# Front end reworked: XN layout split by key half, deeper layer-norm pipeline with buffers lent from V, K/V weights loaded in column halves, Wq moved into XN

A Trainium2 kernel in raw Bass for eight cores, reviewed for correctness before it was run.

## The reference

~~~python
import numpy as np
import jax
import jax.numpy as jnp
def _softmax(x, axis=-1):
    return jax.nn.softmax(x, axis=axis)
def _gelu(x):
    return jax.nn.gelu(x, approximate=True)
def _silu(x):
    return jax.nn.silu(x)
def _sigmoid(x):
    return jax.nn.sigmoid(x)
def _layernorm(x, axis=-1, eps=1e-5):
    m = jnp.mean(x, axis=axis, keepdims=True)
    v = jnp.var(x, axis=axis, keepdims=True)
    return (x - m) / jnp.sqrt(v + eps)
def _scatter_add(tgt, idx, src, axis=0):
    return tgt.at[idx].add(src)
def _segment_sum(src, seg, n):
    return jax.ops.segment_sum(src, seg, n)
kernel_name = 'mk_prb_d1_jaxref_1024_aeea22'
def setup_inputs(seed: int = 0):
    np.random.seed(seed)
    _w = jnp.asarray
    def _L0_attn_setup():
        import jax, jax.numpy as jnp
        import numpy as np
        NUM_HEADS = 16
        ENCODER_DIM = 1024
        HEAD_DIM = ENCODER_DIM // NUM_HEADS
        BATCH, SEQ_LEN = (2, 2048)
        def alibi_slopes(num_heads):
            x = (2.0 ** 8) ** (1.0 / num_heads)
            return jnp.asarray([1.0 / x ** (i + 1) for i in range(num_heads)], dtype=jnp.float32)
        key = jax.random.key(seed)
        ks = jax.random.split(key, 9)
        d = ENCODER_DIM
        s = 0.02
        return {'inputs': jax.random.normal(ks[0], (BATCH, SEQ_LEN, d), dtype=jnp.float32), 'Wq': jax.random.normal(ks[1], (d, d), dtype=jnp.float32) * s, 'bq': jax.random.normal(ks[2], (d,), dtype=jnp.float32) * s, 'Wk': jax.random.normal(ks[3], (d, d), dtype=jnp.float32) * s, 'bk': jax.random.normal(ks[4], (d,), dtype=jnp.float32) * s, 'Wv': jax.random.normal(ks[5], (d, d), dtype=jnp.float32) * s, 'bv': jax.random.normal(ks[6], (d,), dtype=jnp.float32) * s, 'Wo': jax.random.normal(ks[7], (d, d), dtype=jnp.float32) * s, 'bo': jax.random.normal(ks[8], (d,), dtype=jnp.float32) * s}
    _L0_attn_in = _L0_attn_setup()
    def _L0_ffn_setup():
        import jax, jax.numpy as jnp
        import numpy as np
        D_IN, D_HID = (1024, 4096)
        def _ternary(key, shape):
            return jax.random.randint(key, shape, -1, 2).astype(jnp.float32)
        def _tlin(x, w, s):
            return jnp.einsum('bsi,oi->bso', x, w) * s
        key = jax.random.key(seed)
        ks = jax.random.split(key, 12)
        inv = lambda fan: 1.0 / np.sqrt(fan).astype(np.float32)
        return {'x': jax.random.normal(ks[0], (4, 2048, D_IN), dtype=jnp.float32), 'w1_w': _ternary(ks[1], (D_HID, D_IN)), 'w1_s': jax.random.uniform(ks[2], (D_HID,), dtype=jnp.float32) * inv(D_IN), 'w2_w': _ternary(ks[3], (D_HID, D_IN)), 'w2_s': jax.random.uniform(ks[4], (D_HID,), dtype=jnp.float32) * inv(D_IN), 'h1_w': _ternary(ks[5], (D_HID, D_HID)), 'h1_s': jax.random.uniform(ks[6], (D_HID,), dtype=jnp.float32) * inv(D_HID), 'h2_w': _ternary(ks[7], (D_HID, D_HID)), 'h2_s': jax.random.uniform(ks[8], (D_HID,), dtype=jnp.float32) * inv(D_HID), 'w3_w': _ternary(ks[9], (D_IN, D_HID)), 'w3_s': jax.random.uniform(ks[10], (D_IN,), dtype=jnp.float32) * inv(D_HID)}
    _L0_ffn_in = _L0_ffn_setup()
    _d = {
        "L0_attn_inputs": _L0_attn_in["inputs"],
        "L0_attn_Wq": _L0_attn_in["Wq"],
        "L0_attn_bq": _L0_attn_in["bq"],
        "L0_attn_Wk": _L0_attn_in["Wk"],
        "L0_attn_bk": _L0_attn_in["bk"],
        "L0_attn_Wv": _L0_attn_in["Wv"],
        "L0_attn_bv": _L0_attn_in["bv"],
        "L0_attn_Wo": _L0_attn_in["Wo"],
        "L0_attn_bo": _L0_attn_in["bo"],
        "L0_ffn_w1_w": _L0_ffn_in["w1_w"],
        "L0_ffn_w1_s": _L0_ffn_in["w1_s"],
        "L0_ffn_w2_w": _L0_ffn_in["w2_w"],
        "L0_ffn_w2_s": _L0_ffn_in["w2_s"],
        "L0_ffn_h1_w": _L0_ffn_in["h1_w"],
        "L0_ffn_h1_s": _L0_ffn_in["h1_s"],
        "L0_ffn_h2_w": _L0_ffn_in["h2_w"],
        "L0_ffn_h2_s": _L0_ffn_in["h2_s"],
        "L0_ffn_w3_w": _L0_ffn_in["w3_w"],
        "L0_ffn_w3_s": _L0_ffn_in["w3_s"],
    }
    _x0 = _d["L0_attn_inputs"]
    _d["L0_attn_inputs"] = jax.random.normal(jax.random.fold_in(jax.random.key(seed), 1), (4, 4096, 1024), dtype=_x0.dtype)
    del _x0
    return _d
def reference(L0_attn_inputs, L0_attn_Wq, L0_attn_bq, L0_attn_Wk, L0_attn_bk, L0_attn_Wv, L0_attn_bv, L0_attn_Wo, L0_attn_bo, L0_ffn_w1_w, L0_ffn_w1_s, L0_ffn_w2_w, L0_ffn_w2_s, L0_ffn_h1_w, L0_ffn_h1_s, L0_ffn_h2_w, L0_ffn_h2_s, L0_ffn_w3_w, L0_ffn_w3_s):
    def _L0_attn_ref(inputs, Wq, bq, Wk, bk, Wv, bv, Wo, bo):
        import jax, jax.numpy as jnp
        import numpy as np
        NUM_HEADS = 16
        ENCODER_DIM = 1024
        HEAD_DIM = ENCODER_DIM // NUM_HEADS
        BATCH, SEQ_LEN = (2, 2048)
        def alibi_slopes(num_heads):
            x = (2.0 ** 8) ** (1.0 / num_heads)
            return jnp.asarray([1.0 / x ** (i + 1) for i in range(num_heads)], dtype=jnp.float32)
        B, S, E = inputs.shape
        H, D = (NUM_HEADS, E // NUM_HEADS)
        def split_heads(x):
            return x.reshape(B, S, H, D).transpose(0, 2, 1, 3)
        q = split_heads(inputs @ Wq + bq)
        k = split_heads(inputs @ Wk + bk)
        v = split_heads(inputs @ Wv + bv)
        pos = jnp.arange(S)
        rel = (pos[None, :] - pos[None, :].T).astype(jnp.float32)
        bias = alibi_slopes(H)[:, None, None] * rel
        scale = 1.0 / jnp.sqrt(jnp.asarray(D, dtype=q.dtype))
        scores = jnp.einsum('bhqd,bhkd->bhqk', q, k) * scale + bias[None]
        attn = jax.nn.softmax(scores, axis=-1)
        ctx = jnp.einsum('bhqk,bhkd->bhqd', attn, v)
        ctx = ctx.transpose(0, 2, 1, 3).reshape(B, S, E)
        return ctx @ Wo + bo
    def _L0_ffn_ref(x, w1_w, w1_s, w2_w, w2_s, h1_w, h1_s, h2_w, h2_s, w3_w, w3_s):
        import jax, jax.numpy as jnp
        import numpy as np
        D_IN, D_HID = (1024, 4096)
        def _ternary(key, shape):
            return jax.random.randint(key, shape, -1, 2).astype(jnp.float32)
        def _tlin(x, w, s):
            return jnp.einsum('bsi,oi->bso', x, w) * s
        h = jax.nn.silu(_tlin(x, w1_w, w1_s)) * _tlin(x, w2_w, w2_s)
        h = jax.nn.gelu(_tlin(h, h1_w, h1_s), approximate=False)
        h = jax.nn.gelu(_tlin(h, h2_w, h2_s), approximate=False)
        return _tlin(h, w3_w, w3_s)
    x = L0_attn_inputs
    xn = _layernorm(x, axis=-1)
    x = x + _L0_attn_ref(xn, L0_attn_Wq, L0_attn_bq, L0_attn_Wk, L0_attn_bk, L0_attn_Wv, L0_attn_bv, L0_attn_Wo, L0_attn_bo) + _L0_ffn_ref(xn, L0_ffn_w1_w, L0_ffn_w1_s, L0_ffn_w2_w, L0_ffn_w2_s, L0_ffn_h1_w, L0_ffn_h1_s, L0_ffn_h2_w, L0_ffn_h2_s, L0_ffn_w3_w, L0_ffn_w3_s)
    return x
~~~

## The kernel before

This version passed the check below.

~~~python
import math
from collections import deque
from contextlib import ExitStack
import numpy as np
import concourse.bass as bass
import concourse.mybir as mybir
from concourse.bass_utils import run_bass_kernel_spmd
F32 = mybir.dt.float32
BF16 = mybir.dt.bfloat16
AF = mybir.ActivationFunctionType
ALU = mybir.AluOpType
B, S, E, H, D = 4, 4096, 1024, 16, 64
DH, QC, NKT = 4096, 2048, 32
THRESH = 64.0
EPS = 1e-5
_xb = (2.0 ** 8) ** (1.0 / H)
SLOPES32 = [float(np.float32(1.0 / _xb ** (i + 1))) for i in range(H)]
def _kt0(h):
    lo = 3968.0 - THRESH / SLOPES32[h]
    return 0 if lo <= 0 else min(NKT - 1, int(math.ceil(lo / 128.0)))
KT0 = [_kt0(h) for h in range(H)]
NP = H // 2
PK0 = [min(KT0[2 * P], KT0[2 * P + 1]) for P in range(NP)]
P0 = [min(P for P in range(NP) if PK0[P] <= kt) for kt in range(NKT)]
KOFF = [sum(NKT - PK0[p] for p in range(P)) * 128 for P in range(NP)]
NPT = sum(NKT - k for k in PK0)
VOFF = [sum(NP - P0[k] for k in range(kt)) * 192 for kt in range(NKT)]
PAIR_ORDER = [7, 0, 6, 1, 5, 2, 4, 3]
BASE = 16512
XN_AT, V_AT, K_AT, Q_AT, TAB_AT = 0, 65536, 116224, 150016, 182784
DYN_AT = TAB_AT + 3840
RESERVE = 130
WHOLE = 1
class Eng:
    def __init__(self, sem):
        self.sem, self.n, self.q, self.passed = sem, 0, [], {}
    def wait(self, *toks):
        for t in toks:
            if t is None:
                continue
            sem, val = t
            if self.passed.get(sem.name, 0) < val:
                self.passed[sem.name] = val
                self.q.append(lambda e, s=sem, v=val: e.wait_ge(s, v))
    def do(self, fn):
        self.n += 1
        self.q.append(lambda e, f=fn, s=self.sem: f(e).then_inc(s, 1))
        return (self.sem, self.n)
    def raw(self, fn):
        self.q.append(fn)
    def dma(self, lane, out, src):
        lane.n += 16
        self.q.append(lambda e, s=lane.sem: e.dma_start(out, src).then_inc(s, 16))
        return (lane.sem, lane.n)
    def run(self, e):
        for f in self.q:
            f(e)
class Lane:
    def __init__(self, sem):
        self.sem, self.n = sem, 0
    def tok(self):
        return (self.sem, self.n) if self.n else None
def build_nc():
    nc = bass.Bass("TRN2", target_bir_lowering=False)
    es = ExitStack()
    xk = nc.dram_tensor("xk", [NKT, 128, E], F32, kind="ExternalInput").ap()
    xT = nc.dram_tensor("xT", [8, 128, QC], F32, kind="ExternalInput").ap()
    WD = {n: nc.dram_tensor(n, [E, E], F32, kind="ExternalInput").ap() for n in ("Wq", "Wk", "Wv", "Wo")}
    cvec = nc.dram_tensor("cvec", [128, 200], F32, kind="ExternalInput").ap()
    w12 = nc.dram_tensor("w12", [32, 128, 2, 8, 128], F32, kind="ExternalInput").ap()
    h1sl = nc.dram_tensor("h1sl", [32, 128, 32, 128], F32, kind="ExternalInput").ap()
    h2sl = nc.dram_tensor("h2sl", [32, 128, 32, 128], F32, kind="ExternalInput").ap()
    w3sl = nc.dram_tensor("w3sl", [8, 128, 32, 128], F32, kind="ExternalInput").ap()
    out = nc.dram_tensor("out", [8, 128, QC], F32, kind="ExternalOutput").ap()
    h_d = nc.dram_tensor("h_d", [2, 128, 32, 1024], BF16, kind="Internal").ap()
    acc_d = nc.dram_tensor("acc_d", [8, 4, 128, 512], F32, kind="Internal").ap()
    nc.alloc_sbuf_tensor("arena", [128, 106368], BF16)
    def sb(name, shape, dt, at):
        return nc.alloc_sbuf_tensor_at(name, shape, dt, offset=BASE + at).ap()
    XN = sb("XN", [128, 2, 8, 2048], BF16, XN_AT)
    V = sb("V", [128, NPT * 192], BF16, V_AT)
    K = sb("K", [128, NPT * 128], BF16, K_AT)
    Q = sb("Q", [128, 8, 2048], BF16, Q_AT)
    Wk = sb("Wk", [128, 8, 1024], BF16, Q_AT)
    Wv = sb("Wv", [128, 8, 1024], BF16, Q_AT + 16384)
    cv = sb("cv", [128, 200], F32, TAB_AT)
    p2 = sb("p2", [128, 512], F32, TAB_AT + 800)
    ws = sb("ws", [128, 64], F32, TAB_AT + 2848)
    idb = sb("idb", [128, 128], BF16, TAB_AT + 3104)
    st = sb("st", [128, 2, 32], F32, TAB_AT + 3360)
    eps = sb("eps", [128, 1], F32, TAB_AT + 3616)
    xin = [sb(f"xin{i}", [128, 1024], F32, DYN_AT + 4096 * i) for i in range(3)]
    xnb = [sb(f"xnb{i}", [128, 1024], BF16, DYN_AT + 12288 + 2048 * i) for i in range(2)]
    idf = sb("idf", [128, 128], F32, DYN_AT + 24576)
    XV = [sb(f"XV{i}", [128, 8, 128], BF16, DYN_AT + 16384 + 2048 * i) for i in range(4)]
    Wq = sb("Wq", [128, 8, 1024], BF16, DYN_AT)
    eT = [sb(f"eT{i}", [128, 512], BF16, DYN_AT + 1024 * i) for i in range(6)]
    CT = [sb(f"CT{i}", [128, 512], F32, DYN_AT + 6144 + 4096 * i) for i in range(2)]
    DN = [sb(f"DN{i}", [128, 512], F32, DYN_AT + 8192 + 4096 * i) for i in range(2)]
    TH = [sb(f"TH{i}", [128, 512], F32, DYN_AT + 14336 + 2048 * i) for i in range(2)]
    HO = [sb(f"HO{i}", [128, 512], BF16, DYN_AT + 18432 + 1024 * i) for i in range(3)]
    AC = [sb(f"AC{i}", [128, 512], F32, DYN_AT + 21504 + 2048 * i) for i in range(2)]
    W12 = [sb(f"W12{i}", [128, 2, 8, 128], BF16, 32768 + 4096 * i) for i in range(4)]
    Wo = sb("Wo", [128, 8, 1024], BF16, 49152)
    HB = [sb("HBa", [128, 32, 1024], BF16, 65536), sb("HBb", [128, 32, 1024], BF16, 0)]
    WB = [sb(f"WB{i}", [128, 32, 128], BF16, 131072 + 8192 * i if i < 2 else Q_AT + 8192 * (i - 2))
          for i in range(6)]
    UO = [sb(f"UO{i}", [128, 512], F32, DYN_AT + 2048 * i) for i in range(3)]
    PS2 = [nc.alloc_psum_tensor(f"PS{i}", [128, 1024], F32).ap() for i in range(4)]
    BK = [PS2[i // 2][:, (i % 2) * 512:(i % 2 + 1) * 512] for i in range(8)]
    def sem(n):
        return es.enter_context(nc.semaphore(n))
    PE, ACT, DVE, POOL, SP = (Eng(sem(n)) for n in ("s_pe", "s_act", "s_dve", "s_pool", "s_sp"))
    def lanes(n, k):
        return [Lane(sem(f"{n}{i}")) for i in range(k)]
    l_x, l_c, l_wk, l_wv, l_wq, l_wo = (lanes("l_x", 3), lanes("l_c", 1)[0], lanes("l_wk", 4),
                                        lanes("l_wv", 4), lanes("l_wq", 1)[0], lanes("l_wo", 1)[0])
    l_w12, l_ho, l_xt, l_ac = lanes("l_w12", 4), lanes("l_ho", 3), lanes("l_xt", 2), lanes("l_ac", 2)
    l_hb, l_wb, l_ua, l_uo = lanes("l_hb", 8), lanes("l_wb", 6), lanes("l_ua", 3), lanes("l_uo", 3)
    bank_free = [None] * 8
    def mms(bank, cols, pieces, spread=None):
        o = BK[bank][:, 0:cols]
        if spread:
            o = o.rearrange("p (h m) -> p h m", h=spread)
        PE.wait(bank_free[bank])
        last = len(pieces) - 1
        for i, (l, r) in enumerate(pieces):
            f = lambda e, l=l, r=r, i=i: e.matmul(o, l, r, start=(i == 0), stop=(i == last))
            if i == last:
                return PE.do(f)
            PE.raw(f)
            yield
    t_cv = SP.dma(l_c, cv[:, :], cvec)
    for i in range(3):
        SP.dma(l_x[i], xin[i][:, :], xk[31 - i])
    for i in range(4):
        for W, nm, lw in ((Wk, "Wk", l_wk), (Wv, "Wv", l_wv)):
            POOL.dma(lw[i], W[:, 2 * i:2 * i + 2, :],
                     WD[nm][256 * i:256 * (i + 1), :].rearrange("(d p) j -> p d j", p=128))
    DVE.raw(lambda e: e.memset(eps[:, :], EPS))
    t_id = DVE.do(lambda e: e.memset(idf[:, :], 1.0))
    POOL.wait(t_id)
    t = POOL.do(lambda e: e.affine_select(idf[:, :], idf[:, :], [[-1, 128]], ALU.is_equal, 0.0,
                                          base=0, channel_multiplier=1))
    POOL.wait(t)
    t_idb = POOL.do(lambda e: e.tensor_copy(idb[:, :], idf[:, :]))
    one2 = float(np.frombuffer(np.uint32(0x3F803F80).tobytes(), np.float32)[0])
    ones = V.bitcast(F32).rearrange("p (t c) -> p t c", c=96)[:, :, 32:64]
    DVE.do(lambda e: e.memset(ones, one2))
    DVE.wait(t_cv)
    for h in range(H):
        DVE.do(lambda e, h=h: e.tensor_scalar(p2[:, h * 32:(h + 1) * 32], cv[:, 168:200], -4095.0,
                                              SLOPES32[h], ALU.add, ALU.mult))
    t = DVE.do(lambda e: e.tensor_scalar(ws[:, 0:32], cv[:, 16:48], 0.5, None, ALU.mult))
    DVE.wait(t)
    t_ws = DVE.do(lambda e: e.tensor_tensor(ws[:, 32:64], ws[:, 0:32], cv[:, 48:80], ALU.mult))
    ACT.wait(t_ws)
    kv_bank = deque([3, 4, 5, 6, 7])
    def k_unit(P, c):
        t0, t1 = max(4 * c, PK0[P]), 4 * c + 4
        n = t1 - t0
        bank = kv_bank[0]
        kv_bank.rotate(-1)
        PE.wait(*[l.tok() for l in l_wk])
        tok = yield from mms(bank, n * 128, [(Wk[:, d, P * 128:(P + 1) * 128],
                                              XN[:, :, d, t0 * 64:t1 * 64]) for d in range(8)], 2)
        ko = KOFF[P] + (t0 - PK0[P]) * 128
        dst = K[:, ko:ko + n * 128].rearrange("p (t h r) -> p h t r", h=2, r=64)
        src = BK[bank][:, 0:n * 128].rearrange("p (h t r) -> p h t r", h=2, r=64)
        ACT.wait(tok)
        bank_free[bank] = ACT.do(lambda e: e.activation(dst, src, AF.Identity, bias=cv[:, P:P + 1], scale=1.0))
        yield
    def v_unit(kt, pa, pb):
        bank = kv_bank[0]
        kv_bank.rotate(-1)
        m = pb - pa
        PE.wait(*[l.tok() for l in l_wv])
        PE.wait(t_xv[kt])
        tok = yield from mms(bank, m * 128, [(XV[kt % 4][:, d, :], Wv[:, d, pa * 128:pb * 128])
                                             for d in range(8)])
        if pb == NP:
            t_vdone[kt] = tok
        vo = VOFF[kt] + (pa - P0[kt]) * 192
        dst = V[:, vo:vo + m * 192].rearrange("p (m s r) -> p m s r", s=3, r=64)[:, :, 0:3:2, :]
        src = BK[bank][:, 0:m * 128].rearrange("p (m s r) -> p m s r", s=2, r=64)
        DVE.wait(tok)
        bank_free[bank] = DVE.do(lambda e: e.tensor_copy(dst, src))
        yield
    def kv_chunk(c):
        for kt in range(4 * c + 3, 4 * c - 1, -1):
            n = NP - P0[kt]
            for pa in range(P0[kt], NP, 4 if n > 4 else n):
                yield from v_unit(kt, pa, min(pa + (4 if n > 4 else n), NP))
        for P in range(NP):
            if PK0[P] < 4 * c + 4:
                yield from k_unit(P, c)
    fill, urgent = deque(), deque()
    whole = [True]
    def pump(n):
        while n > 0 and (fill or urgent):
            if urgent and whole[0]:
                fill.appendleft(urgent.popleft())
            try:
                whole[0] = next(fill[0]) == WHOLE
                n -= 1
            except StopIteration:
                fill.popleft()
                whole[0] = True
    def drain():
        while fill or urgent:
            pump(1000)
    t_apply, t_tr = [None] * NKT, [None] * NKT
    t_ev = [None, None]
    t_xv, t_vdone = {}, {}
    def ln_stats(i):
        s = st[:, i % 2, :]
        x = xin[i % 3]
        DVE.wait(l_x[i % 3].tok())
        if i >= 2:
            DVE.wait(t_apply[i - 2])
        DVE.do(lambda e: e.bn_stats(s[:, 0:6], x[:, 0:512]))
        t = DVE.do(lambda e: e.bn_stats(s[:, 6:12], x[:, 512:1024]))
        DVE.wait(t)
        t = DVE.do(lambda e: e.bn_aggr(s[:, 12:14], s[:, 0:12]))
        ACT.wait(t)
        return ACT.do(lambda e: e.activation(s[:, 14:15], s[:, 13:14], AF.Sqrt, bias=eps[:, 0:1], scale=1.0))
    def ln_apply(i, t_sd):
        s = st[:, i % 2, :]
        DVE.wait(t_sd)
        t = DVE.do(lambda e: e.reciprocal(s[:, 15:16], s[:, 14:15]))
        DVE.wait(t)
        if i >= 2:
            DVE.wait(t_tr[i - 2])
        t_apply[i] = DVE.do(lambda e: e.tensor_scalar(xnb[i % 2][:, :], xin[i % 3][:, :], s[:, 12:13],
                                                      s[:, 15:16], ALU.subtract, ALU.mult))
        if i + 3 < NKT:
            SP.wait(t_apply[i])
            SP.dma(l_x[i % 3], xin[i % 3][:, :], xk[31 - (i + 3)])
    def ln_transpose(i):
        kt = 31 - i
        pt = BK[i % 2].bitcast(BF16)
        PE.wait(t_idb, t_apply[i], t_ev[i % 2])
        for d in range(8):
            f = lambda e, d=d: e.transpose(pt[:, d * 128:(d + 1) * 128],
                                           xnb[i % 2][:, d * 128:(d + 1) * 128], idb[:, :])
            if d < 7:
                PE.raw(f)
        t_tr[i] = PE.do(f)
        ACT.wait(t_tr[i])
        dst = XN[:, :, :, kt * 64:(kt + 1) * 64].rearrange("p h d r -> p d h r")
        src = pt.rearrange("p (d h r) -> p d h r", h=2, r=64)
        t_ev[i % 2] = ACT.do(lambda e: e.copy(dst, src))
        while kt + 4 < NKT and kt + 4 not in t_vdone:
            pump(1)
        POOL.wait(t_ev[i % 2], t_vdone.get(kt + 4))
        t_xv[kt] = POOL.do(lambda e: e.tensor_copy(XV[kt % 4].rearrange("p d (h r) -> p d h r", h=2), dst))
        if kt % 4 == 0:
            PE_after.append((kt // 4, t_ev[i % 2]))
    PE_after = []
    t_sd = ln_stats(0)
    for i in range(NKT):
        t_next = ln_stats(i + 1) if i + 1 < NKT else None
        ln_apply(i, t_sd)
        t_sd = t_next
        ln_transpose(i)
        if PE_after:
            c, tok = PE_after.pop()
            def chunk(c=c, tok=tok):
                PE.wait(tok)
                yield from kv_chunk(c)
            fill.append(chunk())
        pump(19)
    POOL.wait(t_apply[NKT - 1], t_tr[NKT - 1])
    t_wq = POOL.dma(l_wq, Wq[:, :, :], WD["Wq"].rearrange("(d p) j -> p d j", p=128))
    drain()
    t_kv = (PE.sem, PE.n)
    def load_w12(j):
        if j < 64:
            POOL.dma(l_w12[j % 4], W12[j % 4][:, :, :, :], w12[j % 32])
    POOL.wait(t_kv)
    for j in range(4):
        load_w12(j)
    POOL.dma(l_wo, Wo[:, :, :], WD["Wo"].rearrange("(d p) j -> p d j", p=128))
    PE.wait(t_wq)
    t_q = {}
    for qc in range(4):
        for P in PAIR_ORDER:
            bank = kv_bank[0]
            kv_bank.rotate(-1)
            g = mms(bank, 512, [(Wq[:, d, P * 128:(P + 1) * 128], XN[:, 0, d, qc * 512:(qc + 1) * 512])
                                for d in range(8)])
            while True:
                try:
                    next(g)
                except StopIteration as s:
                    tok = s.value
                    break
            eng = (ACT, DVE)[P % 2]
            eng.wait(tok, t_kv)
            o, i_ = Q[:, P, qc * 512:(qc + 1) * 512], BK[bank]
            if eng is ACT:
                f = lambda e, o=o, i_=i_, P=P: e.activation(o, i_, AF.Identity, bias=cv[:, 8 + P:9 + P], scale=1.0)
            else:
                f = lambda e, o=o, i_=i_, P=P: e.tensor_scalar(o, i_, cv[:, 8 + P:9 + P], None, ALU.add)
            t_q[P, qc] = bank_free[bank] = eng.do(f)
    t_qdone = (PE.sem, PE.n)
    f_bank = deque([5, 6, 7])
    t_th = [None, None]
    t_hstore = {}
    n_u = [0]
    def take():
        f_bank.rotate(-1)
        return f_bank[-1]
    def ffn1():
        for T in range(2):
            for hid in range(32):
                j = T * 32 + hid
                PE.wait(l_w12[j % 4].tok())
                for tl in range(2):
                    u = n_u[0]
                    n_u[0] += 1
                    tc = 2 * T + tl
                    W = W12[j % 4]
                    th, ho = TH[u % 2], HO[u % 3]
                    x = [XN[:, 0, d, tc * 512:(tc + 1) * 512] for d in range(8)]
                    b1 = take()
                    tok = yield from mms(b1, 512, [(W[:, 0, d, :], x[d]) for d in range(8)])
                    ACT.wait(tok, t_th[u % 2])
                    t = ACT.do(lambda e, th=th, b1=b1, hid=hid: e.activation(
                        th[:, :], BK[b1], AF.Tanh, bias=0.0, scale=ws[:, hid:hid + 1]))
                    DVE.wait(t)
                    t_u = bank_free[b1] = DVE.do(lambda e, th=th, b1=b1: e.scalar_tensor_tensor(
                        th[:, :], th[:, :], 1.0, BK[b1], ALU.add, ALU.mult))
                    yield WHOLE
                    b2 = take()
                    tok = yield from mms(b2, 512, [(W[:, 1, d, :], x[d]) for d in range(8)])
                    DVE.wait(tok, t_u, l_ho[u % 3].tok())
                    t = bank_free[b2] = t_th[u % 2] = DVE.do(
                        lambda e, th=th, ho=ho, b2=b2, hid=hid: e.scalar_tensor_tensor(
                            ho[:, :], BK[b2], ws[:, 32 + hid:33 + hid], th[:, :], ALU.mult, ALU.mult))
                    SP.wait(t)
                    SP.dma(l_ho[u % 3], h_d[T][:, hid, tl * 512:(tl + 1) * 512], ho[:, :])
                    if tl == 1:
                        POOL.wait(tok)
                        load_w12(j + 4)
                    yield WHOLE
                if hid == 31:
                    t_hstore[T] = [l.tok() for l in l_ho]
    t_ctx = {}
    n_a = [0]
    acc_tok = {}
    def wo(qc):
        def load(fo):
            a = n_a[0] % 2
            n_a[0] += 1
            SP.wait(l_ac[a].tok(), t_qdone)
            t = SP.dma(l_xt[a], AC[a][:, :], xT[fo][:, qc * 512:(qc + 1) * 512])
            return a, t
        nxt = [load(0), load(1)]
        PE.wait(l_wo.tok(), *[t_ctx[P, qc] for P in range(NP)])
        for fo in range(8):
            a, t_x = nxt.pop(0)
            bank = take()
            tok = yield from mms(bank, 512, [(Wo[:, P, fo * 128:(fo + 1) * 128],
                                              Q[:, P, qc * 512:(qc + 1) * 512]) for P in range(NP)])
            DVE.wait(tok, t_x)
            t = bank_free[bank] = DVE.do(lambda e, a=a, bank=bank, fo=fo: e.scalar_tensor_tensor(
                AC[a][:, :], BK[bank], cv[:, 152 + fo:153 + fo], AC[a][:, :], ALU.add, ALU.add))
            SP.wait(t)
            acc_tok[fo, qc] = SP.dma(l_ac[a], acc_d[fo, qc], AC[a][:, :])
            if fo + 2 < 8:
                nxt.append(load(fo + 2))
            yield WHOLE
    events = []
    for qc in range(4):
        for P in PAIR_ORDER:
            for kt in range(PK0[P], NKT):
                events.append((qc, P, kt))
    rate = (2048 + 192 - RESERVE) / len(events)
    s_bank = deque([0, 1, 2])
    n_e = [0]
    t_av = [None] * 6
    cd_tok = [None, None]
    n_g = [0]
    pend = deque()
    def norm():
        qc, P, i, t, _ = pend.popleft()
        DVE.wait(t)
        t = DVE.do(lambda e: e.reciprocal(DN[i][:, :], DN[i][:, :]))
        DVE.wait(t)
        t = DVE.do(lambda e: e.tensor_tensor(CT[i][:, :], CT[i][:, :], DN[i][:, :], ALU.mult))
        DVE.wait(t)
        t_ctx[P, qc] = DVE.do(lambda e: e.tensor_scalar(Q[:, P, qc * 512:(qc + 1) * 512], CT[i][:, :],
                                                        cv[:, 144 + P:145 + P], None, ALU.add))
        if all((p, qc) in t_ctx for p in range(NP)):
            urgent.append(wo(qc))
    def qk(ev):
        qc, P, kt = ev
        got = []
        sides = [s for s in (0, 1) if kt >= KT0[2 * P + s]]
        PE.wait(t_q[P, qc])
        banks = []
        for s in sides:
            banks.append(s_bank[0])
            s_bank.rotate(-1)
            PE.wait(bank_free[banks[-1]])
        ko = KOFF[P] + (kt - PK0[P]) * 128
        for s, bank in zip(sides, banks):
            f = lambda e, s=s, bank=bank: e.matmul(
                BK[bank], K[64 * s:64 * s + 64, ko:ko + 128],
                Q[64 * s:64 * s + 64, P, qc * 512:(qc + 1) * 512],
                start=True, stop=True, tile_position=(64 * s, 0))
            tok = PE.do(f)
            slot = n_e[0] % 6
            n_e[0] += 1
            got.append((s, bank, slot, tok))
        out_ = []
        for s, bank, slot, tok in got:
            h = 2 * P + s
            ACT.wait(tok, t_av[slot], t_qdone)
            t = bank_free[bank] = ACT.do(lambda e, bank=bank, slot=slot, h=h: e.activation(
                eT[slot][:, :], BK[bank], AF.Exp, bias=p2[:, h * 32 + kt:h * 32 + kt + 1], scale=0.125))
            out_.append((s, slot, t))
        return ev, out_
    def av(item):
        (qc, P, kt), sides = item
        for s, slot, t in sides:
            PE.wait(t)
            if kt == KT0[2 * P + s]:
                PE.wait(bank_free[3 + s])
            vo = VOFF[kt] + (P - P0[kt]) * 192 + 64 * s
            f = lambda e, s=s, slot=slot, vo=vo: e.matmul(
                BK[3 + s], V[:, vo:vo + 128], eT[slot][:, :],
                start=(kt == KT0[2 * P + s]), stop=(kt == NKT - 1))
            t_av[slot] = PE.do(f)
        if kt == NKT - 1:
            i = n_g[0] % 2
            n_g[0] += 1
            while len(pend) >= 2:
                norm()
            DVE.wait((PE.sem, PE.n), t_qdone)
            DVE.do(lambda e: e.tensor_copy(CT[i][0:64, :], BK[3][0:64, :]))
            bank_free[3] = DVE.do(lambda e: e.tensor_copy(DN[i][0:64, :], BK[3][64:128, :]))
            DVE.do(lambda e: e.tensor_copy(CT[i][64:128, :], BK[4][64:128, :]))
            t = bank_free[4] = DVE.do(lambda e: e.tensor_copy(DN[i][64:128, :], BK[4][0:64, :]))
            pend.append([qc, P, i, t, 0])
    fill.append(ffn1())
    credit = 0.0
    prev = None
    for ev in events:
        cur = qk(ev)
        credit += rate
        k = int(credit)
        credit -= k
        pump((k + 1) // 2)
        if prev is not None:
            av(prev)
        prev = cur
        for p in pend:
            p[4] += 1
        if pend and pend[0][4] >= 3:
            norm()
        pump(k // 2)
    av(prev)
    t_attn = (PE.sem, PE.n)
    while pend:
        norm()
    slabs = []
    for T in range(2):
        slabs += [(T, 0, i) for i in range(32)] + [(T, 1, i) for i in range(32)] + [(T, 2, i) for i in range(8)]
    def load_wb(s, *toks):
        if s < len(slabs):
            _, stg, i = slabs[s]
            POOL.wait(*toks)
            POOL.dma(l_wb[s % 6], WB[s % 6][:, :, :], (h1sl, h2sl, w3sl)[stg][i])
    def load_h(T, *toks):
        SP.wait(*toks)
        SP.wait(*t_hstore[T])
        for c in range(8):
            SP.dma(l_hb[c], HB[T][:, 4 * c:4 * c + 4, :], h_d[T][:, 4 * c:4 * c + 4, :])
    last_wo = urgent.pop()
    load_h(0, t_attn)
    for s in range(2):
        load_wb(s, t_attn)
    drain()
    fill.append(last_wo)
    drain()
    t_a = (PE.sem, PE.n)
    for s in range(2, 6):
        load_wb(s, t_a)
    p_free = [[bank_free[2 * i], bank_free[2 * i + 1]] for i in range(4)]
    n_p = [0]
    n_o = [0]
    accq = deque()
    def load_acc(k):
        if k < 32:
            T, r = divmod(k, 16)
            fo, n = divmod(r, 2)
            u = k % 3
            SP.wait(l_uo[u].tok(), acc_tok[fo, 2 * T + n], t_attn)
            accq.append((u, SP.dma(l_ua[u], UO[u][:, :], acc_d[fo, 2 * T + n])))
    t_act_last = None
    for s, (T, stg, i) in enumerate(slabs):
        src = HB[(T + stg) % 2]
        dst = HB[(T + stg + 1) % 2]
        W = WB[s % 6]
        pp = n_p[0] % 4
        n_p[0] += 1
        PE.wait(l_wb[s % 6].tok(), *p_free[pp])
        if i == 0 and stg > 0:
            PE.wait(t_act_last)
        toks = []
        for n in range(2):
            o = PS2[pp][:, n * 512:(n + 1) * 512]
            for c in range(32):
                if stg == 0 and i == 0 and n == 0 and c % 4 == 0:
                    PE.wait(l_hb[c // 4].tok())
                f = lambda e, o=o, W=W, c=c, n=n, src=src: e.matmul(
                    o, W[:, c, :], src[:, c, n * 512:(n + 1) * 512], start=(c == 0), stop=(c == 31))
                if c == 31:
                    toks.append(PE.do(f))
                else:
                    PE.raw(f)
        load_wb(s + 6, toks[1])
        if stg < 2:
            ACT.wait(toks[1])
            if T == 1 and stg == 0 and i == 0:
                ACT.wait(t_w3)
            c0 = 80 + 32 * stg + i
            t_act_last = ACT.do(lambda e, dst=dst, pp=pp, i=i, c0=c0: e.activation(
                dst[:, i, :], PS2[pp], AF.Gelu, bias=0.0, scale=cv[:, c0:c0 + 1]))
            p_free[pp] = [t_act_last]
            if stg == 1 and i == 31 and T == 0:
                load_h(1, toks[1])
            if stg == 1 and i == 28 and T == 0:
                for k in range(3):
                    load_acc(k)
        else:
            p_free[pp] = []
            for n in range(2):
                u, t_l = accq.popleft()
                DVE.wait(toks[n], t_l)
                t = DVE.do(lambda e, u=u, pp=pp, n=n, i=i: e.scalar_tensor_tensor(
                    UO[u][:, :], PS2[pp][:, n * 512:(n + 1) * 512], cv[:, 160 + i:161 + i], UO[u][:, :],
                    ALU.mult, ALU.add))
                p_free[pp].append(t)
                SP.wait(t)
                SP.dma(l_uo[u], out[i][:, (2 * T + n) * 512:(2 * T + n + 1) * 512], UO[u][:, :])
                load_acc(n_o[0] + 3)
                n_o[0] += 1
            t_w3 = toks[1]
    for l in l_uo:
        SP.wait(l.tok())
    with nc.Block() as blk:
        @blk.sync
        def _(e):
            SP.run(e)
        @blk.gpsimd
        def _(e):
            POOL.run(e)
        @blk.tensor
        def _(e):
            PE.run(e)
        @blk.scalar
        def _(e):
            ACT.run(e)
        @blk.vector
        def _(e):
            DVE.run(e)
    es.close()
    return nc
def own_rows(par):
    return (np.arange(NKT)[:, None] * 128 + par * 64 + np.arange(64)[None, :]).reshape(-1)
def make_inputs(ins):
    f32 = np.float32
    x = np.asarray(ins["L0_attn_inputs"], dtype=f32)
    def col(n, k):
        return np.asarray(ins[n], f32).reshape(k, 128).T
    def slab(w):
        o, i = w.shape
        return np.ascontiguousarray(np.asarray(w, f32).reshape(o // 128, 128, i // 128, 128).transpose(0, 3, 2, 1))
    shared = {n: np.ascontiguousarray(np.asarray(ins["L0_attn_" + n], f32)) for n in ("Wq", "Wk", "Wv", "Wo")}
    shared["w12"] = np.ascontiguousarray(np.stack([slab(np.asarray(ins["L0_ffn_w1_w"])),
                                                   slab(np.asarray(ins["L0_ffn_w2_w"]))], axis=2))
    shared["h1sl"] = slab(np.asarray(ins["L0_ffn_h1_w"]))
    shared["h2sl"] = slab(np.asarray(ins["L0_ffn_h2_w"]))
    shared["w3sl"] = slab(np.asarray(ins["L0_ffn_w3_w"]))
    in_maps = []
    for c in range(8):
        b, par = c // 2, c % 2
        m = dict(shared)
        xb = x[b].reshape(NKT, 2, 64, E)
        m["xk"] = np.ascontiguousarray(np.concatenate([xb[:, par], xb[:, 1 - par]], axis=1))
        m["xT"] = np.ascontiguousarray(x[b][own_rows(par)].T).reshape(8, 128, QC)
        cvec = np.zeros((128, 200), f32)
        for at, n, k in ((0, "L0_attn_bk", 8), (8, "L0_attn_bq", 8), (16, "L0_ffn_w1_s", 32),
                         (48, "L0_ffn_w2_s", 32), (80, "L0_ffn_h1_s", 32), (112, "L0_ffn_h2_s", 32),
                         (144, "L0_attn_bv", 8), (152, "L0_attn_bo", 8), (160, "L0_ffn_w3_s", 8)):
            cvec[:, at:at + k] = col(n, k)
        p = np.arange(128)
        within = np.where(p < 64, p + 64 * par, p - 64 + 64 * (1 - par))
        cvec[:, 168:200] = within[:, None] + 128 * np.arange(NKT)[None, :]
        m["cvec"] = cvec
        in_maps.append(m)
    return in_maps
def kernel(**inputs):
    in_maps = make_inputs(inputs)
    nc = build_nc()
    res = run_bass_kernel_spmd(nc, in_maps, core_ids=list(range(8)))
    o = np.empty((B, S, E), dtype=np.float32)
    for c in range(8):
        o[c // 2, own_rows(c % 2)] = res.results[c]["out"].reshape(E, QC).T
    return o
~~~

## The change

The change shortens the layer-norm and K/V phase. It runs statistics three tiles ahead and normalisation two ahead, using seven input buffers and three normalised buffers, some of them lent from parts of V that are filled late. Wk and Wv arrive in column halves so that the first V units can start early, and V is evacuated on ScalarE. XN is split by key half so that its dead quarter can receive Wq while the remaining K/V work goes on, with Wo following into the same place after the Q projection.

~~~diff
--- before.py
+++ after.py
@@ -76,9 +76,9 @@
     acc_d = nc.dram_tensor("acc_d", [8, 4, 128, 512], F32, kind="Internal").ap()
     nc.alloc_sbuf_tensor("arena", [128, 106368], BF16)
     def sb(name, shape, dt, at):
         return nc.alloc_sbuf_tensor_at(name, shape, dt, offset=BASE + at).ap()
-    XN = sb("XN", [128, 2, 8, 2048], BF16, XN_AT)
+    XN = sb("XN", [128, 2, 2, 8, 1024], BF16, XN_AT)
     V = sb("V", [128, NPT * 192], BF16, V_AT)
     K = sb("K", [128, NPT * 128], BF16, K_AT)
     Q = sb("Q", [128, 8, 2048], BF16, Q_AT)
     Wk = sb("Wk", [128, 8, 1024], BF16, Q_AT)
@@ -86,15 +86,16 @@
     cv = sb("cv", [128, 200], F32, TAB_AT)
     p2 = sb("p2", [128, 512], F32, TAB_AT + 800)
     ws = sb("ws", [128, 64], F32, TAB_AT + 2848)
     idb = sb("idb", [128, 128], BF16, TAB_AT + 3104)
-    st = sb("st", [128, 2, 32], F32, TAB_AT + 3360)
+    st = sb("st", [128, 4, 16], F32, TAB_AT + 3360)
     eps = sb("eps", [128, 1], F32, TAB_AT + 3616)
-    xin = [sb(f"xin{i}", [128, 1024], F32, DYN_AT + 4096 * i) for i in range(3)]
-    xnb = [sb(f"xnb{i}", [128, 1024], BF16, DYN_AT + 12288 + 2048 * i) for i in range(2)]
+    xin = [sb(f"xin{i}", [128, 1024], F32, DYN_AT + 4096 * i if i < 3 else V_AT + 2304 + 4096 * (i - 3))
+           for i in range(7)]
+    xnb = [sb(f"xnb{i}", [128, 1024], BF16, DYN_AT + 12288 + 2048 * i if i < 2 else V_AT) for i in range(3)]
     idf = sb("idf", [128, 128], F32, DYN_AT + 24576)
     XV = [sb(f"XV{i}", [128, 8, 128], BF16, DYN_AT + 16384 + 2048 * i) for i in range(4)]
-    Wq = sb("Wq", [128, 8, 1024], BF16, DYN_AT)
+    Wq = sb("Wq", [128, 8, 1024], BF16, 49152)
     eT = [sb(f"eT{i}", [128, 512], BF16, DYN_AT + 1024 * i) for i in range(6)]
     CT = [sb(f"CT{i}", [128, 512], F32, DYN_AT + 6144 + 4096 * i) for i in range(2)]
     DN = [sb(f"DN{i}", [128, 512], F32, DYN_AT + 8192 + 4096 * i) for i in range(2)]
     TH = [sb(f"TH{i}", [128, 512], F32, DYN_AT + 14336 + 2048 * i) for i in range(2)]
@@ -112,10 +113,10 @@
         return es.enter_context(nc.semaphore(n))
     PE, ACT, DVE, POOL, SP = (Eng(sem(n)) for n in ("s_pe", "s_act", "s_dve", "s_pool", "s_sp"))
     def lanes(n, k):
         return [Lane(sem(f"{n}{i}")) for i in range(k)]
-    l_x, l_c, l_wk, l_wv, l_wq, l_wo = (lanes("l_x", 3), lanes("l_c", 1)[0], lanes("l_wk", 4),
-                                        lanes("l_wv", 4), lanes("l_wq", 1)[0], lanes("l_wo", 1)[0])
+    l_x, l_c, l_wk, l_wv, l_wq, l_wo = (lanes("l_x", 7), lanes("l_c", 1)[0], lanes("l_wk", 2),
+                                        lanes("l_wv", 2), lanes("l_wq", 1)[0], lanes("l_wo", 1)[0])
     l_w12, l_ho, l_xt, l_ac = lanes("l_w12", 4), lanes("l_ho", 3), lanes("l_xt", 2), lanes("l_ac", 2)
     l_hb, l_wb, l_ua, l_uo = lanes("l_hb", 8), lanes("l_wb", 6), lanes("l_ua", 3), lanes("l_uo", 3)
     bank_free = [None] * 8
     def mms(bank, cols, pieces, spread=None):
@@ -130,24 +131,29 @@
                 return PE.do(f)
             PE.raw(f)
             yield
     t_cv = SP.dma(l_c, cv[:, :], cvec)
-    for i in range(3):
-        SP.dma(l_x[i], xin[i][:, :], xk[31 - i])
-    for i in range(4):
-        for W, nm, lw in ((Wk, "Wk", l_wk), (Wv, "Wv", l_wv)):
-            POOL.dma(lw[i], W[:, 2 * i:2 * i + 2, :],
-                     WD[nm][256 * i:256 * (i + 1), :].rearrange("(d p) j -> p d j", p=128))
+    slot_of = [i % 7 if i < 14 else (i - 14) % 3 for i in range(NKT)]
+    slot_next = [next((j for j in range(i + 1, NKT) if slot_of[j] == slot_of[i]), None) for i in range(NKT)]
+    def load_x(i):
+        return SP.dma(l_x[slot_of[i]], xin[slot_of[i]][:, :], xk[31 - i])
+    t_x = {i: load_x(i) for i in range(7)}
     DVE.raw(lambda e: e.memset(eps[:, :], EPS))
     t_id = DVE.do(lambda e: e.memset(idf[:, :], 1.0))
     POOL.wait(t_id)
     t = POOL.do(lambda e: e.affine_select(idf[:, :], idf[:, :], [[-1, 128]], ALU.is_equal, 0.0,
                                           base=0, channel_multiplier=1))
     POOL.wait(t)
     t_idb = POOL.do(lambda e: e.tensor_copy(idb[:, :], idf[:, :]))
+    t_w = {}
+    for hf, after in ((1, 1), (0, 4)):
+        POOL.wait(t_x[after])
+        for W, nm, lw in ((Wv, "Wv", l_wv), (Wk, "Wk", l_wk)):
+            cols = slice(512 * hf, 512 * hf + 512)
+            t_w[nm, hf] = POOL.dma(lw[hf], W[:, :, cols], WD[nm][:, cols].rearrange("(d p) j -> p d j", p=128))
     one2 = float(np.frombuffer(np.uint32(0x3F803F80).tobytes(), np.float32)[0])
     ones = V.bitcast(F32).rearrange("p (t c) -> p t c", c=96)[:, :, 32:64]
-    DVE.do(lambda e: e.memset(ones, one2))
+    DVE.do(lambda e: e.memset(ones[:, VOFF[16] // 192:, :], one2))
     DVE.wait(t_cv)
     for h in range(H):
         DVE.do(lambda e, h=h: e.tensor_scalar(p2[:, h * 32:(h + 1) * 32], cv[:, 168:200], -4095.0,
                                               SLOPES32[h], ALU.add, ALU.mult))
@@ -160,11 +166,12 @@
         t0, t1 = max(4 * c, PK0[P]), 4 * c + 4
         n = t1 - t0
         bank = kv_bank[0]
         kv_bank.rotate(-1)
-        PE.wait(*[l.tok() for l in l_wk])
+        PE.wait(t_w["Wk", P // 4])
+        c0 = (t0 % 16) * 64
         tok = yield from mms(bank, n * 128, [(Wk[:, d, P * 128:(P + 1) * 128],
-                                              XN[:, :, d, t0 * 64:t1 * 64]) for d in range(8)], 2)
+                                              XN[:, :, c // 4, d, c0:c0 + n * 64]) for d in range(8)], 2)
         ko = KOFF[P] + (t0 - PK0[P]) * 128
         dst = K[:, ko:ko + n * 128].rearrange("p (t h r) -> p h t r", h=2, r=64)
         src = BK[bank][:, 0:n * 128].rearrange("p (h t r) -> p h t r", h=2, r=64)
         ACT.wait(tok)
@@ -173,26 +180,26 @@
     def v_unit(kt, pa, pb):
         bank = kv_bank[0]
         kv_bank.rotate(-1)
         m = pb - pa
-        PE.wait(*[l.tok() for l in l_wv])
-        PE.wait(t_xv[kt])
+        PE.wait(t_w["Wv", pa // 4], t_xv[kt])
         tok = yield from mms(bank, m * 128, [(XV[kt % 4][:, d, :], Wv[:, d, pa * 128:pb * 128])
                                              for d in range(8)])
-        if pb == NP:
+        if pa == P0[kt]:
             t_vdone[kt] = tok
         vo = VOFF[kt] + (pa - P0[kt]) * 192
         dst = V[:, vo:vo + m * 192].rearrange("p (m s r) -> p m s r", s=3, r=64)[:, :, 0:3:2, :]
         src = BK[bank][:, 0:m * 128].rearrange("p (m s r) -> p m s r", s=2, r=64)
-        DVE.wait(tok)
-        bank_free[bank] = DVE.do(lambda e: e.tensor_copy(dst, src))
+        ACT.wait(tok)
+        bank_free[bank] = ACT.do(lambda e: e.copy(dst, src))
         yield
-    def kv_chunk(c):
-        for kt in range(4 * c + 3, 4 * c - 1, -1):
-            n = NP - P0[kt]
-            for pa in range(P0[kt], NP, 4 if n > 4 else n):
-                yield from v_unit(kt, pa, min(pa + (4 if n > 4 else n), NP))
-        for P in range(NP):
+    def kv_units(c, kts, hf):
+        for kt in kts:
+            pa = max(P0[kt], 4 * hf)
+            if pa < 4 * hf + 4:
+                yield from v_unit(kt, pa, 4 * hf + 4)
+    def k_units(c, hf):
+        for P in range(4 * hf + 3, 4 * hf - 1, -1):
             if PK0[P] < 4 * c + 4:
                 yield from k_unit(P, c)
     fill, urgent = deque(), deque()
     whole = [True]
@@ -210,85 +217,108 @@
         while fill or urgent:
             pump(1000)
     t_apply, t_tr = [None] * NKT, [None] * NKT
     t_ev = [None, None]
-    t_xv, t_vdone = {}, {}
+    t_xv, t_vdone, t_sd = {}, {}, {}
     def ln_stats(i):
-        s = st[:, i % 2, :]
-        x = xin[i % 3]
-        DVE.wait(l_x[i % 3].tok())
-        if i >= 2:
-            DVE.wait(t_apply[i - 2])
+        s = st[:, i % 4, :]
+        x = xin[slot_of[i]]
+        DVE.wait(t_x[i])
+        if i >= 4:
+            DVE.wait(t_apply[i - 4])
         DVE.do(lambda e: e.bn_stats(s[:, 0:6], x[:, 0:512]))
         t = DVE.do(lambda e: e.bn_stats(s[:, 6:12], x[:, 512:1024]))
         DVE.wait(t)
         t = DVE.do(lambda e: e.bn_aggr(s[:, 12:14], s[:, 0:12]))
         ACT.wait(t)
-        return ACT.do(lambda e: e.activation(s[:, 14:15], s[:, 13:14], AF.Sqrt, bias=eps[:, 0:1], scale=1.0))
-    def ln_apply(i, t_sd):
-        s = st[:, i % 2, :]
-        DVE.wait(t_sd)
+        t_sd[i] = ACT.do(lambda e: e.activation(s[:, 14:15], s[:, 13:14], AF.Sqrt, bias=eps[:, 0:1], scale=1.0))
+    def ln_apply(i):
+        s = st[:, i % 4, :]
+        DVE.wait(t_sd[i])
         t = DVE.do(lambda e: e.reciprocal(s[:, 15:16], s[:, 14:15]))
         DVE.wait(t)
-        if i >= 2:
-            DVE.wait(t_tr[i - 2])
-        t_apply[i] = DVE.do(lambda e: e.tensor_scalar(xnb[i % 2][:, :], xin[i % 3][:, :], s[:, 12:13],
+        if i >= 3:
+            DVE.wait(t_tr[i - 3])
+        t_apply[i] = DVE.do(lambda e: e.tensor_scalar(xnb[i % 3][:, :], xin[slot_of[i]][:, :], s[:, 12:13],
                                                       s[:, 15:16], ALU.subtract, ALU.mult))
-        if i + 3 < NKT:
+        if slot_next[i] is not None:
             SP.wait(t_apply[i])
-            SP.dma(l_x[i % 3], xin[i % 3][:, :], xk[31 - (i + 3)])
+            t_x[slot_next[i]] = load_x(slot_next[i])
     def ln_transpose(i):
         kt = 31 - i
         pt = BK[i % 2].bitcast(BF16)
         PE.wait(t_idb, t_apply[i], t_ev[i % 2])
         for d in range(8):
             f = lambda e, d=d: e.transpose(pt[:, d * 128:(d + 1) * 128],
-                                           xnb[i % 2][:, d * 128:(d + 1) * 128], idb[:, :])
+                                           xnb[i % 3][:, d * 128:(d + 1) * 128], idb[:, :])
             if d < 7:
                 PE.raw(f)
         t_tr[i] = PE.do(f)
         ACT.wait(t_tr[i])
-        dst = XN[:, :, :, kt * 64:(kt + 1) * 64].rearrange("p h d r -> p d h r")
+        c0 = (kt % 16) * 64
+        dst = XN[:, :, kt // 16, :, c0:c0 + 64].rearrange("p h d r -> p d h r")
         src = pt.rearrange("p (d h r) -> p d h r", h=2, r=64)
         t_ev[i % 2] = ACT.do(lambda e: e.copy(dst, src))
         while kt + 4 < NKT and kt + 4 not in t_vdone:
             pump(1)
         POOL.wait(t_ev[i % 2], t_vdone.get(kt + 4))
         t_xv[kt] = POOL.do(lambda e: e.tensor_copy(XV[kt % 4].rearrange("p d (h r) -> p d h r", h=2), dst))
-        if kt % 4 == 0:
-            PE_after.append((kt // 4, t_ev[i % 2]))
-    PE_after = []
-    t_sd = ln_stats(0)
+        def work(kt=kt, t_n=t_ev[i % 2]):
+            c = kt // 4
+            if c == 7:
+                yield from kv_units(c, [kt], 1)
+                if kt == 28:
+                    PE.wait(t_n)
+                    yield from k_units(c, 1)
+                    yield from kv_units(c, [31, 30, 29, 28], 0)
+                    yield from k_units(c, 0)
+            else:
+                yield from kv_units(c, [kt], 1)
+                yield from kv_units(c, [kt], 0)
+                if kt % 4 == 0:
+                    PE.wait(t_n)
+                    yield from k_units(c, 1)
+                    yield from k_units(c, 0)
+        fill.append(work())
+    def ones_at(k0, k1):
+        return ones[:, VOFF[k0] // 192:VOFF[k1] // 192, :]
+    t_half = None
+    for i in range(3):
+        ln_stats(i)
+    for i in range(2):
+        ln_apply(i)
     for i in range(NKT):
-        t_next = ln_stats(i + 1) if i + 1 < NKT else None
-        ln_apply(i, t_sd)
-        t_sd = t_next
+        if i + 3 < NKT:
+            ln_stats(i + 3)
+        if i + 2 < NKT:
+            ln_apply(i + 2)
+        if i == 14:
+            DVE.do(lambda e: e.memset(ones_at(2, 16), one2))
         ln_transpose(i)
-        if PE_after:
-            c, tok = PE_after.pop()
-            def chunk(c=c, tok=tok):
-                PE.wait(tok)
-                yield from kv_chunk(c)
-            fill.append(chunk())
-        pump(19)
-    POOL.wait(t_apply[NKT - 1], t_tr[NKT - 1])
-    t_wq = POOL.dma(l_wq, Wq[:, :, :], WD["Wq"].rearrange("(d p) j -> p d j", p=128))
+        pump(18)
+        if t_half is None and 15 in t_vdone:
+            t_half = (PE.sem, PE.n)
+            POOL.wait(t_half)
+            t_wq = POOL.dma(l_wq, Wq[:, :, :], WD["Wq"].rearrange("(d p) j -> p d j", p=128))
+    DVE.wait(t_tr[29])
+    DVE.do(lambda e: e.memset(ones_at(0, 2), one2))
     drain()
     t_kv = (PE.sem, PE.n)
     def load_w12(j):
         if j < 64:
             POOL.dma(l_w12[j % 4], W12[j % 4][:, :, :, :], w12[j % 32])
     POOL.wait(t_kv)
     for j in range(4):
         load_w12(j)
-    POOL.dma(l_wo, Wo[:, :, :], WD["Wo"].rearrange("(d p) j -> p d j", p=128))
     PE.wait(t_wq)
+    def own(d, qc):
+        return XN[:, 0, qc // 2, d, (qc % 2) * 512:(qc % 2 + 1) * 512]
     t_q = {}
     for qc in range(4):
         for P in PAIR_ORDER:
             bank = kv_bank[0]
             kv_bank.rotate(-1)
-            g = mms(bank, 512, [(Wq[:, d, P * 128:(P + 1) * 128], XN[:, 0, d, qc * 512:(qc + 1) * 512])
+            g = mms(bank, 512, [(Wq[:, d, P * 128:(P + 1) * 128], own(d, qc))
                                 for d in range(8)])
             while True:
                 try:
                     next(g)
@@ -303,8 +333,10 @@
             else:
                 f = lambda e, o=o, i_=i_, P=P: e.tensor_scalar(o, i_, cv[:, 8 + P:9 + P], None, ALU.add)
             t_q[P, qc] = bank_free[bank] = eng.do(f)
     t_qdone = (PE.sem, PE.n)
+    POOL.wait(t_qdone)
+    POOL.dma(l_wo, Wo[:, :, :], WD["Wo"].rearrange("(d p) j -> p d j", p=128))
     f_bank = deque([5, 6, 7])
     t_th = [None, None]
     t_hstore = {}
     n_u = [0]
@@ -321,9 +353,9 @@
                     n_u[0] += 1
                     tc = 2 * T + tl
                     W = W12[j % 4]
                     th, ho = TH[u % 2], HO[u % 3]
-                    x = [XN[:, 0, d, tc * 512:(tc + 1) * 512] for d in range(8)]
+                    x = [own(d, tc) for d in range(8)]
                     b1 = take()
                     tok = yield from mms(b1, 512, [(W[:, 0, d, :], x[d]) for d in range(8)])
                     ACT.wait(tok, t_th[u % 2])
                     t = ACT.do(lambda e, th=th, b1=b1, hid=hid: e.activation(
~~~

## The check

The check is the build for the chip, then a run in the instruction-level simulator with its race detector on. The run must end, and the outputs must be finite and agree with the reference within bounds. The ways it can end:

A. it passes
B. a data race: two accesses to the same memory (SBUF, PSUM or DRAM) that nothing orders, a PSUM bank conflict among them
C. a semaphore race: a wait that different increments can meet, or an increment or clear that is not ordered with a wait and can change what the wait sees
D. deadlock or hang: instructions wait on each other for ever, whether the build finds the cycle, the simulator stops, or the run times out
E. NaN or inf turns up in an output or on the way
F. wrong values: finite, but they differ from the reference by more than the check allows
G. a read of memory that was never written or still holds another tile's data, or an access out of bounds
H. the build refuses the kernel: no space, an operand or instruction that the hardware rules do not allow, or a check of the builder such as low-precision accumulation
I. the chip stops the program with an error

## The review, before the run

Geometry first. The thresholds give `PK0 = [30,29,27,23,15,0,0,0]`. `P0` is 5 for kt 0–14, 4 for 15–22, 3 for 23–26, 2 for 27–28, 1 for 29 and 0 for 30–31. NPT is 132 tiles of 384 bytes.

**Buffers lent from V.**
- `VOFF[2]//192` is 6 (byte 2304) and `VOFF[16]//192` is 49 (byte 18816).
- `xnb[2]` covers bytes 0–2048 and `xin[3..6]` cover 2304–18688. Tiles for kt 16–31 touch neither.
- The three memsets cover tiles 49–132, 6–49 and 0–6, so every ones column is written.

**Memset of tiles 6–49 at `i == 14`.** `slot_of` gives slots 3–6 their last use at i = 10..13, and `slot_next` is None for those. `ln_stats(17)`, just before the memset, executes `DVE.wait(t_apply[i - 4])`, which is `t_apply[13]`. All readers and DMA writers of the lent space are therefore done.

**Memset of tiles 0–6.** `xnb[2]` is last used at i = 29, and `DVE.wait(t_tr[29])` covers it. ScalarE's V copies for kt 1 and 0 may run beside this memset, but they write columns 0–63 and 128–191 of each tile while the memset writes 64–127. The earlier version already interleaved strided XN writes and reads without order, so exact disjointness is enough.

**V data into lent space.** The copy for kt = 15 waits on its matmul, which follows `t_xv[15]`, the evacuation, `t_tr[16]` and `t_apply[16]`. That is later than `t_apply[13]`. For kt 1, PE has already run the transposes of i = 29.

**Reads of V in attention.** PE waits for `t_q[7, 0]`, a VectorE token after the last memset, and for ScalarE's exp token after all V copies.

**Wq over XN.** With `[128, 2, 2, 8, 1024]`, byte 49152 is h = 1, half 1, exactly 16384 bytes.
- The load follows `POOL.wait(t_half)`, taken only once `15 in t_vdone`.
- `fill` is first in, first out, so `work(16)`, with its `k_units` for chunk 4, precedes `work(15)` on PE.
- PE waited for `t_xv[16]`, so GpSimd's reads of that half are finished, and ScalarE's writes come before those.
- Chunks c < 4 stay in half 0. W12 occupies h = 1, half 0, and still waits for `t_kv`. Wo now waits for `t_qdone`.

**Indexing.** A chunk never straddles the halves, since `c // 4` equals `kt // 16`. `own(d, qc)` picks half `qc // 2`, matching the transposed write.

**XV ring.** `t_vdone` is now set at `pa == P0[kt]`.
- For P0 < 4 that is the hf = 0 unit, which runs last.
- For P0 ≥ 4 only hf = 1 runs.
- At kt = 27 the loop pumps until `t_vdone[31]` exists, and `work(28)` is already queued to provide it.

**Layer-norm rings.**
- `st` has four slots of 16 columns, and reuse waits for `t_apply[i - 4]`.
- `xnb` reuse waits for `t_tr[i - 3]`, set one trip earlier.
- Each `t_x[j]` exists before `ln_stats(j)`; for j = 17 the load is emitted at trip 12 and consumed at trip 14.
- Lane values are 16 for i 0–6, 32 for 7–13, then 48 upwards on slots 0–2.

**Weights.** Each half has its own lane, and units wait for `t_w[..., P // 4]` or `t_w[..., pa // 4]`. No unit crosses column 512. The fp32-to-bf16 cast stays on GpSimd's queue.

**PSUM.** K/V banks 3–7 wait for `bank_free`, now always a ScalarE token. Banks 0 and 1 are safe for attention, because PE waited for the last evacuation through `t_n`.

**Deadlock.** Every wait names a token already emitted, so emission order satisfies all of them. Old DYN overlaps still close through `t_qdone` or PE tokens.

**Least trusted.** `POOL.wait(t_x[after])` reads lanes `l_x[1]` and `l_x[4]` at 16, while the second load on lane `l_x[1]` is not ordered after that wait. The second load is issued only after the first landed and was consumed, so 16 can be met only by the first. The wait also guards no data.

Numerics are unchanged: same products, same bf16 rounding of V.

A 88%, B 4%, C 3%, D 1%, E 0.5%, F 1.5%, G 0.5%, H 1%, I 0.5%

Forecast: A

## The result

The version passed the check. It also gave the right result on a Trainium2 chip.

## Why

The pass shows that the race detector found nothing unordered and that the values agree. Which orders do the work is read from the code; the slips below were not run.

**Input and normalised tiles lent from V.** `VOFF[2]` is 6 tiles and `VOFF[16]` is 49 tiles of 384 bytes, so `xnb[2]` ends at byte 2048 below 2304, and `xin[6]` ends at 18688 below 18816.
- Only ones columns of tiles 49 and up are written at the start, by `memset(ones[:, VOFF[16] // 192:, :], one2)`.
- Tiles 6–49 are filled under `if i == 14:`. Slots 3–6 serve i = 10..13 last. By that point VectorE has waited on its own semaphore beyond `t_apply[13]`, last of all after the reciprocal of `ln_apply(16)`; the call `DVE.wait(t_apply[i - 4])` for i = 17 emits no instruction, because `Eng.wait` drops a value already passed.
- Tiles 0–6 follow `DVE.wait(t_tr[29])`, the last read of `xnb[2]`.
- V data for kt = 15 down to 0 reach lent bytes through a chain of matmul, `t_xv`, evacuation and transpose that ends after those uses.

Keeping the old whole-buffer `memset(ones, one2)` at the front would have written into `xin[3..6]` while the first loads were landing, with nothing between them.

**Ring of four XV tiles.** GpSimd overwrites a slot after `t_vdone.get(kt + 4)`. Units now run head pairs 4–7 first, and for kt 28–31 the other half is deferred to `work(28)`. The change to `if pa == P0[kt]:` makes the token belong to the last unit in every case. With the old `pb == NP`, the token of kt = 31 would have come from its first unit, and the copy for kt = 27 into the same slot could have overtaken the deferred one.

**Wq over XN.** Byte 49152 is exactly h = 1, half 1, 16384 bytes long. The load waits for `t_half`, taken once `15 in t_vdone`. `fill` is first in, first out, so all of `work(16)`, with `k_units` of chunk 4, is on PE before the V unit of kt = 15. PE has also waited for `t_xv[16]`, so GpSimd's reads are done. Testing for 16 instead would have been too early: that token is set before the K units of chunk 4 are emitted, and `pump(18)` can stop between them. `t_wq` is always defined, because the trip for kt = 11 cannot leave its pump loop before 15 is in `t_vdone`.

**Wo over Wq.** It moved behind `POOL.wait(t_qdone)`. In its old place, before the Q projection, it would have overwritten Wq.

**Layout.** A chunk of four key tiles lies in one half, so `c // 4` equals `kt // 16`, and `own(d, qc)` reads with `qc // 2`. A mismatch would have read the columns of other tokens, or columns not yet written.

**Statistics and tokens.** `st` has four slots and is reused after `t_apply[i - 4]`; `xnb` has three and waits for `t_tr[i - 3]`. Each `t_x[j]` is created before `ln_stats(j)` asks for it: for j = 17 the load is emitted in trip 12 and used in trip 14.

**Attention's reads.** V copies are now on ScalarE. PE covers them with the exp token, and covers the last memset with `t_q[7, 0]`, a VectorE token.

The evidence does not settle how much time the change saves, nor which of the orders would be missed if removed, since no run leaves one out.

## On a chip

The chip run gave the right result, so the simulator pass held there, but the chip run is evidence about the interleavings it met. The Trainium skill's page "PSUM — Partial Sum Buffer" says that two engines on one bank and quadrant at once raise an error and can return wrong data, so other timings rest on the bank tokens in the code; longer or repeated chip runs are not shown.

## The review in hindsight

The forecast was right. The deciding steps were those that followed borrowed memory from its last user to its next: the byte ranges of `xnb[2]` and `xin[3..6]` against `VOFF`, the order of `work(16)` before `work(15)` for the Wq load, and `t_vdone` moved to `pa == P0[kt]`.

The place given least trust, `POOL.wait(t_x[after])`, was closed correctly in the review itself: the second load on each lane is issued only after the first has landed and been used, so the value 16 has one source. The check did not object.

There is one real gap. The review never showed that `t_half` is set inside the loop, though `PE.wait(t_wq)` needs it. The line that shows it is `while kt + 4 < NKT and kt + 4 not in t_vdone:`, which at kt = 11 at the latest forces 15 into `t_vdone`.

For the memset at `i == 14` its conclusion was right, but the call it named emits no instruction, since `Eng.wait` drops a value already passed; the waits that stand are on later VectorE values, the nearest of them after the reciprocal in `ln_apply(16)`.

## What to carry to other kernels

When a change lends part of one buffer to another, write down both byte ranges, the last use of the loan and the first write of the owner, and look for the token that links them; initial fills such as the ones columns count as writes. When units are reordered, check that a "done" token still belongs to the last reader. When a load is placed over a dead region, show that every reader and earlier writer, on each engine, was emitted before the token was taken and must be finished before the token can be met.
